# A change to a kernel

A Trainium2 kernel in raw Bass. Each change is traced through the code before it is run; then its result is given, and at the end why.

## The inputs

From the reference program:

~~~python
kernel_name = 'mk_flamingo_gated_d1_seqx_r8_8a0301'
~~~

The reference program's inputs, by name, type and shape:

~~~text
x: float32 [128, 64, 128]
ctx_1024: float32 [128, 64, 128]
g_xattn: float32 [1]
g_ffn: float32 [1]
L0_xattn_W_q: float32 [128, 128]
L0_xattn_b_q: float32 [128]
L0_xattn_W_k: float32 [128, 128]
L0_xattn_b_k: float32 [128]
L0_xattn_W_v: float32 [128, 128]
L0_xattn_b_v: float32 [128]
L0_xattn_W_o: float32 [128, 128]
L0_xattn_b_o: float32 [128]
L0_ffn_w_red: float32 [128, 16]
L0_ffn_wg: float32 [8, 16]
L0_ffn_W1: float32 [8, 128, 256]
L0_ffn_b1: float32 [8, 256]
L0_ffn_W2: float32 [8, 256, 128]
L0_ffn_b2: float32 [8, 128]
~~~

## The kernel

This version passes the check below. Parts that the changes do not touch are left out, as marked.

~~~python
from contextlib import ExitStack
import concourse.bass as bass
from concourse import mybir
ALU = mybir.AluOpType
ACT = mybir.ActivationFunctionType
F32 = mybir.dt.float32
BF16 = mybir.dt.bfloat16
U32 = mybir.dt.uint32
I32 = mybir.dt.int32
AX_X = mybir.AxisListType.X
P = 128
D = 128
H = 16
DK = D // H
S = 64
B = 128
N = B * S
UNIT = P
CU = 4
CT = CU * UNIT
NC_ = N // CT
NU = N // UNIT
# ... lines 23 to 26 left out
EPS = 1e-5
ISC = float(DK) ** -0.5
NE = 8
GD = 16
HID = 256
HH = HID // P
# ... lines 33 to 38 stand in the diff
    with es:
        def sb(name, shape, dt=F32):
            return es.enter_context(nc.sbuf_tensor(name, shape, dt))
        def pb(name, shape, dt=F32):
            return es.enter_context(nc.psum_tensor(name, shape, dt))
        def sem(name):
            return es.enter_context(nc.semaphore(name))
        x_t = x.rearrange("(t two) s d -> (two s) t d", two=2)
        c_t = ctx_in.rearrange("(t two) s d -> (two s) t d", two=2)
        out_rows = out.rearrange("b s d -> (b s) d")
        records = nc.dram_tensor("records", [NT * P, RW], F32, kind="Internal").ap()
        ident = sb("ident", [P, P])
        w16 = sb("w16", [P, 2, G, GH, HR])
        wv = sb("wv", [P, D])
        wo = sb("wo", [P, 2, CJ, D])
        b16 = sb("b16", [P, 2, G])
# ... lines 55 to 61 stand in the diff
        ksum = sb("ksum", [P, 32])
        mhalf = sb("mhalf", [P, CU])
        tri = sb("tri", [P, P], BF16)
# ... lines 65 to 72 stand in the diff
        wred = sb("wred", [P, GD])
        wredT = sb("wredT", [GD, P])
        wgs = sb("wgs", [NE, GD])
        wg2 = sb("wg2", [NE, GD])
        wgn = sb("wgn", [NE, GD])
# ... lines 78 to 84 stand in the diff
        XR = sb("XR", [P, NU, RW])
        X = XR[:, :, 0:D]
        XC = [sb(f"XC{i}", [P, CU, D]) for i in range(2)]
        C = [sb(f"C{i}", [P, CU, D]) for i in range(2)]
        st = sb("st", [P, CU, 6])
# ... lines 90 to 96 stand in the diff
        Q16 = [sb(f"Q16{i}", [P, G, CT]) for i in range(2)]
        qb = sb("qb", [P, G, CT], BF16)
        kT = [sb(f"kT{i}", [P, G, CT]) for i in range(2)]
        kb = sb("kb", [P, G, CT], BF16)
        Kd = [sb(f"Kd{i}", [P, G, GH, CT], BF16) for i in range(2)]
        Qd = [sb(f"Qd{i}", [P, G, GH, CT]) for i in range(2)]
        V = [sb(f"V{i}", [P, CU, H, 32]) for i in range(2)]
        mx = sb("mx", [P, CU, G, GH, HR])
# ... lines 105 to 116 stand in the diff
        w2 = kd0[:, NE * HID:2 * NE * HID].rearrange("p (e m c) -> p e m c", e=NE, m=HH)
        b2r = kd1[:, 0:NE * D].rearrange("p (e c) -> p e c", e=NE)
        qd0 = Qd[0][:, :, :, :].rearrange("p g h t -> p (g h t)")
        rr = [qd0[:, RW * i:RW * i + RW] for i in range(NB)]
        at = RW * NB
        fo = [qd0[:, at + D * i:at + D * i + D] for i in range(NB)]
        at += D * NB
        ft, fx, fxT = ([qd0[:, at + D * (2 * k + i):at + D * (2 * k + i) + D] for i in range(2)] for k in range(3))
        at += 6 * D
        w1s = [qd0[:, at + HID * i:at + HID * i + HID] for i in range(2)]
        at += 2 * HID
        fh = [qd0[:, at + HID * i:at + HID * i + HID].rearrange("p (m t) -> p m t", m=HH) for i in range(2)]
        cmpt = Qd[1][:, 0, 0:2, :].rearrange("p a b -> p (a b)")[:, 0:NT * NE].rearrange("p (t e) -> p t e", e=NE)
        oh = (Qd[1][:, 1, 0, :].bitcast(BF16))[:, 0:NU * NE].rearrange("p (u e) -> p u e", e=NE)
        s2p = [pb(f"s2p{i}", [P, 512]) for i in range(2)]
        s1p = [pb(f"s1p{i}", [P, 512]) for i in range(2)]
        pvp = pb("pvp", [P, 512])
        m0 = pb("m0", [P, 512])
        m1 = pb("m1", [P, 512])
        m2 = pb("m2", [P, 512])
        w_in = sem("w_in")
        memset_done = sem("memset_done")
        x_in = [sem(f"x_in{i}") for i in range(2)]
# ... lines 140 to 153 left out
        xb_ok = sem("xb_ok")
# ... lines 155 to 162 left out
        k_sb = sem("k_sb")
# ... lines 164 to 167 left out
        mx_ok = sem("mx_ok")
        mT_ps = sem("mT_ps")
        s2_ps = sem("s2_ps")
        pt_ok = sem("pt_ok")
        pv_ps = sem("pv_ps")
        rec_ok = sem("rec_ok")
        ot_ok = sem("ot_ok")
        o_ps = sem("o_ps")
        x1_ok = sem("x1_ok")
# ... lines 177 to 181 left out
        wgn_ok = sem("wgn_ok")
        wgT_ok = sem("wgT_ok")
        wc_ok = sem("wc_ok")
        chain = sem("chain")
        pchain = sem("pchain")
        gs1 = sem("gs1")
        g_stat = sem("g_stat")
        g_rstd = sem("g_rstd")
        g_xn = sem("g_xn")
        g_pay = sem("g_pay")
        g_tr = sem("g_tr")
        g_xT = sem("g_xT")
        g_lg = sem("g_lg")
        g_lgv = sem("g_lgv")
        diff_ok = sem("diff_ok")
        ex_ok = sem("ex_ok")
        oh_ok = sem("oh_ok")
        cnt_ps = sem("cnt_ps")
# ... lines 200 to 207 left out
        f_w = sem("f_w")
        f_h = sem("f_h")
        f_g = sem("f_g")
        f_o = sem("f_o")
        f_t = sem("f_t")
        f_out = sem("f_out")
# ... lines 214 to 236 stand in the diff
            with eng.Fori(1, NT // NB, 1) as i:
                for q in range(NB):
                    step(NB * i + q, q, 2, True)
            for k in range(NT, NT + 2):
                step(k, k % NB, 3 if k > NT else 2, False)
        block = es.enter_context(nc.Block())
        @block.sync
        def _(sp):
            sp.wait_ge(memset_done, 1)
            sp.dma_start(wq[:, :], W_q).then_inc(w_in, 16)
            sp.dma_start(wk[:, :], W_k).then_inc(w_in, 16)
            sp.dma_start(wv[:, :], W_v).then_inc(w_in, 16)
            for i, b_ in enumerate((b_q, b_k)):
                sp.dma_start(brow[:, i, :, :, 0:DK], b_.rearrange("(o g h d) -> o g h d", o=1, g=G, h=GH)).then_inc(w_in, 16)
            for b in range(2):
                for j in range(CJ):
                    r = 32 * j + HR * b
                    sp.dma_start(wo[r:r + DK, b], W_o.rearrange("(j g d) n -> j d g n", j=CJ, g=4)[j]).then_inc(w_in, 16)
            sp.dma_start(bv[:, :], b_v.rearrange("(o n) -> o n", o=1).to_broadcast([P, D])).then_inc(w_in, 16)
            sp.dma_start(bo[:, :], b_o.rearrange("(o n) -> o n", o=1).to_broadcast([P, D])).then_inc(w_in, 16)
            sp.dma_start(gx[:, :], g_xattn.rearrange("(o n) -> o n", o=1).to_broadcast([P, 1])).then_inc(w_in, 16)
            sp.dma_start(gf[:, :], g_ffn.rearrange("(o n) -> o n", o=1).to_broadcast([P, 1])).then_inc(w_in, 16)
            sp.dma_start(wred[:, :], w_red).then_inc(w_in, 16)
            sp.dma_start(wgs[:, :], wg).then_inc(w_in, 16)
            sp.dma_start(b1s[:, :], b1.rearrange("e (m p) -> (e m) p", m=HH)).then_inc(w_in, 16)
# ... lines 262 to 268 stand in the diff
                    sp.wait_ge(xb_ok, s + 1)
                    sp.dma_start(XC[p][:, :, :], x_t[:, cu]).then_inc(x_in[p], 16)
                    sp.dma_start(C[p][:, :, :], c_t[:, cu]).then_inc(c_in[p], 16)
                if proj:
                    if isinstance(s, int) and s == 0:
                        sp.wait_ge(memset_done, 2)
                    if not isinstance(s, int) or s >= 2:
                        sp.wait_ge(s1_ps, 2 * CU * (s - 1))
                    sp.wait_ge(kb_ok, 2 * s + 2)
                    for g in range(G):
                        for h in range(GH):
                            r = slice(HR * h, HR * h + DK)
                            sp.dma_start(Kd[p][r, g, h, :], kb[r, g, :]).then_inc(kd_in[p], 16)
            steps(sp, step)
            sp.wait_ge(s1_ps, 2 * NU)
            sp.dma_start(w1[:, :, :], W1.rearrange("e c h -> c e h")).then_inc(we_in, 16)
            for e in range(NE):
                sp.dma_start(w2[:, e], W2.rearrange("e (m p) c -> e p m c", m=HH)[e]).then_inc(we_in, 16)
            sp.dma_start(kd1[:, 0:NE * D],
                         b2.rearrange("(o e) c -> o (e c)", o=1).to_broadcast([P, NE * D])).then_inc(we_in, 16)
            sp.wait_ge(rec_out, 16 * NU)
            sp.wait_ge(g_lgv, NC_)
            def load(i, q):
                if not isinstance(i, int):
                    sp.wait_ge(scat[q], (i - q) * (16 // NB))
                sp.dma_start(rr[q], records[bass.ds(P * i, P), :]).then_inc(r_in[q], 16)
            for q in range(NB):
                load(q, q)
            with sp.Fori(1, NT // NB, 1) as k:
                for q in range(NB):
                    load(NB * k + q, q)
            for q in range(NB):
                sp.wait_ge(scat[q], 16 * (NT // NB))
        @block.gpsimd
        def _(pool):
            nc.gpsimd.memset(brow[:, :, :, :, :], 0.0).then_inc(pool_step, 1)
            nc.gpsimd.memset(one[:, :], 1.0)
            nc.gpsimd.memset(mhalf[:, :], -0.5)
# ... lines 307 to 309 left out
            nc.gpsimd.memset(ident[:, :], 0.0).then_inc(pool_step, 1)
            pool.wait_ge(pool_step, 2)
            nc.gpsimd.affine_select(out=ident[:, :], in_=ident[:, :], compare_op=ALU.not_equal, fill=1.0, base=0,
                                    pattern=[[-1, P]], channel_multiplier=1).then_inc(setup_p, 1)
            nc.gpsimd.memset(V[0][:, :, :, :], 0.0)
            nc.gpsimd.memset(V[1][:, :, :, :], 0.0).then_inc(setup_p, 1)
# ... lines 316 to 330 left out
            nc.gpsimd.iota(tile_i[:, :], pattern=[[1, NT]], base=0, channel_multiplier=0)
            nc.gpsimd.iota(token[:, :], pattern=[[P, NU]], base=0, channel_multiplier=1).then_inc(pchain, 1)
# ... lines 333 to 335 left out
            nc.gpsimd.tensor_copy(tile_no[:, :], tile_i[:, :])
            nc.gpsimd.tensor_copy(XR[:, :, R_ID].bitcast(I32), token[:, :])
            nc.gpsimd.memset(blank[:, R_ID:R_ID + 1].bitcast(I32), N).then_inc(pchain, 1)
            pool.wait_ge(pchain, 2)
            pool.dma_start(records.rearrange("(t p) w -> p t w", p=P),
                           blank[:, :].rearrange("p (o w) -> p o w", o=1).to_broadcast([P, NT, RW])).then_inc(fill_ok, 16)
            pool.wait_ge(nrm_ok, 1)
            nc.gpsimd.tensor_tensor(nrm[:, 1:2], nrm[:, 0:1], nrm[:, 3:4], ALU.pow).then_inc(nrm_ok, 1)
            pool.wait_ge(setup_a, 1)
            pool.wait_ge(w_in, 16 * NW)
            nc.gpsimd.tensor_scalar(tgbo[:, :], bo[:, :], tg[:, 0:1], None, ALU.mult).then_inc(pool_step, 1)
            pool.wait_ge(pool_step, 3)
            def norm(c, p):
                pool.wait_ge(stats, c + 1)
                nc.gpsimd.tensor_tensor(rstd[:, :], ve[:, :], mhalf[:, :], ALU.pow).then_inc(rstd_ok, 1)
                pool.wait_ge(rstd_ok, c + 1)
                if not isinstance(c, int) or c >= 1:
                    pool.wait_ge(xT_ps, c)
                settle(pool)
                for u in range(CU):
                    i = nc.gpsimd.tensor_scalar(xn[:, u, :], XC[p][:, u, :],
                                                mv[:, u, 0:1], rstd[:, u:u + 1], ALU.subtract, ALU.mult)
                i.then_inc(xn_ok, 1)
                for u in range(CU):
# ... lines 360 to 377 stand in the diff
            for u in range(NU):
                nc.gpsimd.indirect_dma_start(out=records, out_offset=bass.IndirectOffsetOnAxis(ap=pos[:, u:u + 1], axis=0),
                                             in_=XR[:, u, :], in_offset=None).then_inc(rec_out, 16)
            def scatter(i, q):
                pool.wait_ge(f_out, i + 1)
                settle(pool)
                nc.gpsimd.indirect_dma_start(
                    out=out_rows, out_offset=bass.IndirectOffsetOnAxis(ap=rr[q][:, R_ID:R_ID + 1].bitcast(U32), axis=0),
# ... lines 386 to 391 left out
        def _(act):
# ... lines 393 to 396 left out
            nc.scalar.activation(b16[:, 1, :], m0[:, G:2 * G], ACT.Copy).then_inc(setup_a, 1)
            act.wait_ge(setup_a, 3)
            nc.scalar.activation(tgf[:, :], gf[:, :], ACT.Tanh).then_inc(setup_a, 1)
            def exp(s, u):
                c = s - 2
                for g in range(G):
                    act.wait_ge(s2_ps, 2 * CU * c + 2 * u + g + 1)
                    if u < 2:
                        if not isinstance(s, int) or s >= 3:
                            act.wait_ge(pv_ps, CU * c + u - 1)
                    else:
# ... lines 408 to 416 stand in the diff
                if attend:
                    exp(s, 0)
                if proj:
                    if not isinstance(s, int) or s >= 1:
                        act.wait_ge(kd_in[1 - p], kd_count(s, p))
                    for g, m in enumerate((m0, m1)):
                        act.wait_ge(k_ps, 2 * s + g + 1)
                        nc.scalar.activation(kb[:, g, :], m[:, :], ACT.Identity, bias=b16[:, 1, g:g + 1]).then_inc(kb_ok, 1)
                if attend:
                    for u in range(1, CU):
                        exp(s, u)
                if proj:
                    for g, m in enumerate((m0, m1)):
                        nc.scalar.activation(kT[p][:, g, :], m[:, :], ACT.Identity, bias=b16[:, 1, g:g + 1]).then_inc(k_sb, 1)
                if peak:
                    if isinstance(s, int) and s == 1:
                        act.wait_ge(hm_ok, 3)
                    act.wait_ge(qm_ok, 2 * s)
                    for h in range(GH):
                        a = nc.scalar.activation(Qd[1 - p][:, 1, h, :], Q16[1 - p][:, 1, :], ACT.Copy, scale=hmask[:, h:h + 1])
                    a.then_inc(qd_a, 1)
                if proj:
                    for g, m in enumerate(s1p):
# ... lines 440 to 463 stand in the diff
                    i, p = k - 1, 1 - q % 2
                    e = act.value_load(eid[0:1, bass.ds(i, 1)], min_val=0, max_val=NE - 1)
                    act.wait_ge(f_h, i + 1)
                    if not isinstance(i, int) or i >= 2:
                        act.wait_ge(f_o, i - 1)
                    for m in range(HH):
                        a = nc.scalar.activation(fh[p][:, m, :], s1p[p][:, P * m:P * m + P], ACT.Gelu,
                                                 bias=b1c[:, bass.ds(e, 1), m])
# ... lines 472 to 474 left out
        def _(dve):
# ... lines 476 to 482 left out
            nc.vector.tensor_copy(w16[:, 0, :, :, 0:DK], wq[:, :].rearrange("p (g h d) -> p g h d", g=G, h=GH))
            nc.vector.tensor_copy(w16[:, 1, :, :, 0:DK], wk[:, :].rearrange("p (g h d) -> p g h d", g=G, h=GH)).then_inc(setup_v, 1)
            def stat(c, p):
                dve.wait_ge(x_in[p], 16 * (c // 2) + 16 if isinstance(c, int) else 8 * (c - p) + 16)
                if not isinstance(c, int) or c >= 1:
                    dve.wait_ge(xn_ok, c)
                for u in range(CU):
                    i = nc.vector.bn_stats(st[:, u, :], XC[p][:, u, :])
                i.then_inc(stat_step, 1)
                dve.wait_ge(stat_step, 2 * c + 1)
                settle(dve)
# ... lines 494 to 497 left out
                nc.vector.tensor_scalar_add(ve[:, :], mv[:, :, 1], EPS).then_inc(stats, 1)
            def peak_of(s, u):
                for g in range(G):
                    dve.wait_ge(s1_ps, 2 * CU * (s - 1) + 2 * u + g + 1)
                    if u == 0 and g == 0 and (not isinstance(s, int) or s >= 2):
                        dve.wait_ge(mT_ps, 2 * s - 2)
                    nc.vector.tensor_reduce(mx[:, u, g, :, DK], s1p[g][:, :].rearrange("p (h k) -> p h k", h=GH),
                                            AX_X, ALU.max).then_inc(mx_ok, 1)
            def norm_of(s, u):
                n = CU * (s - 2) + u
                dve.wait_ge(pv_ps, n + 1)
                nc.vector.reciprocal(rec[:, :], pvp[:, CJ * S:2 * CJ * S]).then_inc(rec_ok, 1)
                dve.wait_ge(rec_ok, n + 1)
                if u >= 2 or not isinstance(s, int) or s >= 3:
                    dve.wait_ge(o_ps, n - 1)
                nc.vector.tensor_tensor(OT[u % 2][:, :, :].rearrange("p g q -> p (g q)"), pvp[:, 0:CJ * S], rec[:, :],
                                        ALU.mult).then_inc(ot_ok, 1)
            def x1_of(s, u):
                n = CU * (s - 2) + u
                dve.wait_ge(o_ps, n + 1)
                dve.wait_ge(xb_ok, s - 1)
                xu = X[:, bass.ds(n, 1), :].rearrange("p o d -> p (o d)")
                nc.vector.scalar_tensor_tensor(out=xu, in0=m2[:, 0:D], scalar=tg[:, 0:1], in1=xu,
                                               op0=ALU.mult, op1=ALU.add).then_inc(x1_ok, 1)
            vc = [0]
            def link(i):
                vc[0] += 1
                i.then_inc(chain, 1)
                dve.wait_ge(chain, vc[0])
            nc.vector.memset(nrm[:, 3:4], 0.5)
            link(nc.vector.tensor_tensor(wg2[:, :], wgs[:, :], wgs[:, :], ALU.mult))
            nc.vector.tensor_reduce(nrm[:, 0:1], wg2[:, :], AX_X, ALU.add).then_inc(nrm_ok, 1)
            dve.wait_ge(nrm_ok, 2)
            link(nc.vector.tensor_scalar_max(nrm[:, 2:3], nrm[:, 1:2], 1e-4))
            link(nc.vector.reciprocal(nrm[:, 0:1], nrm[:, 2:3]))
# ... lines 533 to 549 stand in the diff
                    norm_of(s, 1)
                    x1_of(s, 0)
                if peak:
                    peak_of(s, 2)
                    peak_of(s, 3)
                if proj and (not isinstance(s, int) or s + 1 < NC_):
                    stat(s + 1, 1 - p)
                if attend:
                    norm_of(s, 2)
                    x1_of(s, 1)
                if peak:
                    for g, m in enumerate(s1p):
                        dve.wait_ge(mT_ps, 2 * (s - 1) + g + 1)
                        nc.vector.tensor_tensor(Q16[1 - p][:, g, :], Q16[1 - p][:, g, :], m[:, :],
                                                ALU.subtract).then_inc(qm_ok, 1)
                    dve.wait_ge(qm_ok, 2 * s - 1)
                    if isinstance(s, int) and s == 1:
                        dve.wait_ge(hm_ok, 3)
                    for h in range(GH):
                        i = nc.vector.tensor_scalar(Qd[1 - p][:, 0, h, :], Q16[1 - p][:, 0, :], hmask[:, h:h + 1], None, ALU.mult)
                    i.then_inc(qd_v, 1)
                if attend:
                    norm_of(s, 3)
                    x1_of(s, 2)
                if proj:
# ... lines 575 to 578 left out
                if attend:
                    x1_of(s, 3)
                if proj:
                    dve.wait_ge(v_ps, s + 1)
                    if isinstance(s, int) and s < 2:
                        dve.wait_ge(setup_p, 2)
                    for b in range(2):
                        r = slice(S * b, S * b + S)
                        i = nc.vector.tensor_tensor(
                            V[p][r, :, :, HR * b:HR * b + DK],
# ... lines 589 to 620 stand in the diff
            def wide(ap):
# ... lines 622 to 629 stand in the diff
            link(nc.vector.reciprocal(col(3), col(1)))
            link(nc.vector.tensor_tensor(col(4), col(2), col(3), ALU.mult))
            dve.wait_ge(setup_a, 4)
            nc.vector.tensor_scalar(XR[:, :, R_GATE], col(4), tgf[:, 0:1], None, ALU.mult).then_inc(gate_ok, 1)
            link(nc.vector.tensor_tensor(ky, ex, wide(col(2)), ALU.is_equal))
            link(nc.vector.tensor_tensor(ky, ky, per_expert(rank[:, :]), ALU.mult))
            link(nc.vector.tensor_reduce(col(5), ky, AX_X, ALU.max))
            nc.vector.tensor_tensor(oh[:, :, :], ky, wide(col(5)), ALU.is_equal).then_inc(oh_ok, 1)
            dve.wait_ge(cnt_ps, 2)
            nc.vector.tensor_copy(tot, m1[:, :].rearrange("p (u e) -> p u e", e=NE))
            link(nc.vector.tensor_copy(ta, m1[:, :].rearrange("p (u e) -> p u e", e=NE)))
            a, b, k = ta, tb, 1
            while k < NU:
                nc.vector.tensor_copy(b[:, 0:k, :], a[:, 0:k, :])
                link(nc.vector.tensor_tensor(b[:, k:NU, :], a[:, k:NU, :], a[:, 0:NU - k, :], ALU.add))
                a, b, k = b, a, 2 * k
            tl = lambda n: col(6 + n)[:, 0:NE]
            link(nc.vector.tensor_scalar_add(tl(0).bitcast(I32), a[:, NU - 1, :], float(P - 1)))
            link(nc.vector.tensor_single_scalar(tl(1).bitcast(I32), tl(0).bitcast(I32), 7, ALU.arith_shift_right))
            nc.vector.tensor_copy(tl(2), tl(1).bitcast(I32))
            link(nc.vector.tensor_copy(tl(3), tl(1).bitcast(I32)))
            c, d, k = 3, 4, 1
            while k < NE:
                nc.vector.tensor_copy(tl(d)[:, 0:k], tl(c)[:, 0:k])
                link(nc.vector.tensor_tensor(tl(d)[:, k:NE], tl(c)[:, k:NE], tl(c)[:, 0:NE - k], ALU.add))
                c, d, k = d, c, 2 * k
            link(nc.vector.tensor_tensor(tl(5), tl(c), tl(2), ALU.subtract))
            link(nc.vector.tensor_scalar_mul(tl(5), tl(5), float(P)))
            link(nc.vector.tensor_tensor(b, a, tot, ALU.subtract))
            link(nc.vector.tensor_tensor(b, b, per_expert(tl(5)), ALU.add))
# ... lines 660 to 662 left out
            nc.vector.tensor_copy(pos[:, :], col(1)).then_inc(pos_ok, 1)
# ... lines 664 to 668 left out
            nc.vector.tensor_scalar_min(eid[:, :], cnt, float(NE - 1)).then_inc(eid_ok, 1)
            dve.wait_ge(eid_ok, 1)
            dve.wait_ge(we_in, 16 * (2 + NE))
            def ft_norm(i, q):
# ... lines 673 to 679 left out
                nc.vector.tensor_scalar(fx[p], rr[q][:, 0:D], rr[q][:, R_MEAN:R_MEAN + 1], rr[q][:, R_RSTD:R_RSTD + 1],
                                        ALU.subtract, ALU.mult).then_inc(f_xn, 1)
            def ft_copy(i, q):
# ... lines 683 to 686 left out
                nc.vector.tensor_copy(fxT[p], s2p[p][:, 0:P]).then_inc(f_xT, 1)
            def stage(i, q):
# ... lines 689 to 692 left out
                nc.vector.tensor_copy(w1s[p], w1[:, bass.ds(e, 1), :].rearrange("p o h -> p (o h)")).then_inc(f_w, 1)
            def ft_out(i, q):
# ... lines 695 to 697 left out
                nc.vector.tensor_tensor(ft[p], (m0, m1)[p][:, 0:D], b2r[:, bass.ds(e, 1), :].rearrange("p o c -> p (o c)"),
                                        ALU.add).then_inc(f_t, 1)
# ... lines 700 to 702 left out
                nc.vector.scalar_tensor_tensor(out=fo[q], in0=ft[p], scalar=rr[q][:, R_GATE:R_GATE + 1],
                                               in1=rr[q][:, 0:D], op0=ALU.mult, op1=ALU.add).then_inc(f_out, 1)
# ... lines 705 to 725 left out
        def _(pe):
# ... lines 727 to 733 left out
            nc.tensor.transpose(m1[0:GD, 0:P], wred[:, :], ident[:, :]).then_inc(setup_t, 1)
            pe.wait_ge(wgn_ok, 1)
            nc.tensor.transpose(m2[0:GD, 0:NE], wgn[:, :], ident[0:NE, 0:NE]).then_inc(setup_t, 1)
            pe.wait_ge(wgT_ok, 2)
            nc.tensor.matmul(pvp[:, 0:NE], wredT[:, :], wgT[:, :], start=True, stop=True).then_inc(setup_t, 1)
# ... lines 739 to 741 left out
            def scores2(s, u, p):
                for g in range(G):
                    n = 2 * CU * (s - 2) + 2 * u + g
                    if u or not isinstance(s, int) or s >= 3:
                        pe.wait_ge(pt_ok, n - 1)
                    if u == 0:
                        pe.wait_ge(qd_a if g else qd_v, s - 1)
                    for b in range(2):
                        t = slice(UNIT * u + S * b, UNIT * u + S * b + S)
                        i = nc.tensor.matmul(s2p[g][S * b:S * b + S, :].rearrange("p (h q) -> p h q", h=GH),
                                             kT[p][:, g, t], Qd[p][:, g, :, t], start=True, stop=True)
                    i.then_inc(s2_ps, 1)
            def scores1(s, u, p):
                for g in range(G):
                    n = 2 * CU * (s - 1) + 2 * u + g
                    if u or not isinstance(s, int) or s >= 2:
                        pe.wait_ge(mx_ok, n - 1)
                    for b in range(2):
                        t = slice(UNIT * u + S * b, UNIT * u + S * b + S)
                        i = nc.tensor.matmul(s1p[g][S * b:S * b + S, :].rearrange("p (h q) -> p h q", h=GH),
                                             qb[:, g, t], Kd[p][:, g, :, t], start=True, stop=True)
                    i.then_inc(s1_ps, 1)
            def values(s, u, p):
                n = CU * (s - 2) + u
                pe.wait_ge(pt_ok, 2 * n + 2)
                if u == 0:
                    pe.wait_ge(v_sb, s - 1)
                if u or not isinstance(s, int) or s >= 3:
                    pe.wait_ge(ot_ok, n)
                for j in range(CJ):
                    nc.tensor.matmul(pvp[32 * j:32 * j + 32, CJ * S:2 * CJ * S], ksum[:, :],
                                     PT[u % 2][:, 4 * j:4 * j + 4, :].rearrange("p h q -> p (h q)"),
                                     start=True, stop=False, skip_group_check=True)
                for g in range(4):
                    for j in range(CJ):
                        i = nc.tensor.matmul(pvp[32 * j:32 * j + 32, S * g:S * g + S], V[p][:, u, 4 * j + g, :],
                                             PT[u % 2][:, 4 * j + g, :], start=False, stop=(g == 3), skip_group_check=True)
                i.then_inc(pv_ps, 1)
            def project_out(s, u):
                n = CU * (s - 2) + u
                pe.wait_ge(ot_ok, n + 1)
                if u or not isinstance(s, int) or s > 2:
                    pe.wait_ge(x1_ok, n)
                for g in range(4):
                    for b in range(2):
# ... lines 787 to 793 stand in the diff
                        pe.wait_ge(v_sb, s)
                    for u in range(CU):
                        i = nc.tensor.transpose(m0[:, UNIT * u:UNIT * u + UNIT], xn[:, u, :], ident[:, :])
                    i.then_inc(xT_ps, 1)
                    pe.wait_ge(c_in[p], 16 * (s // 2) + 16 if isinstance(s, int) else 8 * (s - p) + 16)
                    for u in range(CU):
                        i = nc.tensor.transpose(m1[:, UNIT * u:UNIT * u + UNIT], C[p][:, u, :], ident[:, :])
                    i.then_inc(cT_ps, 1)
                if attend:
                    scores2(s, 0, p)
                if peak:
# ... lines 805 to 807 left out
                if proj:
                    pe.wait_ge(xT_sb, s + 1)
                    pe.wait_ge(cT_sb, s + 1)
                    for g, m in enumerate((m0, m1)):
                        nc.tensor.matmul(m[:, :], w16[:, 1, g].rearrange("p h r -> p (h r)"), cT[:, :], start=True,
                                         stop=True).then_inc(k_ps, 1)
                if attend:
                    scores2(s, 1, p)
                    values(s, 0, p)
                if peak:
                    scores1(s, 1, 1 - p)
                if attend:
# ... lines 820 to 822 left out
                if peak:
                    scores1(s, 2, 1 - p)
                if attend:
                    scores2(s, 3, p)
                if peak:
                    scores1(s, 3, 1 - p)
                if attend:
                    values(s, 2, p)
                    project_out(s, 1)
                if peak:
                    pe.wait_ge(mx_ok, 2 * CU * s)
                    for g, m in enumerate(s1p):
                        for u in range(CU):
                            i = nc.tensor.transpose(m[:, UNIT * u:UNIT * u + UNIT],
                                                    mx[:, u, g].rearrange("p h r -> p (h r)"), ident[:, :])
                        i.then_inc(mT_ps, 1)
                if attend:
                    values(s, 3, p)
                if proj:
                    for g, m in enumerate(s1p):
                        if peak:
# ... lines 844 to 849 stand in the diff
                    pe.wait_ge(k_sb, 2 * s + 2)
                    for u in range(CU):
                        i = nc.tensor.matmul(m0[:, D * u:D * u + D], cT[:, UNIT * u:UNIT * u + UNIT], wv[:, :],
                                             start=(u == 0), stop=(u == CU - 1), skip_group_check=True)
# ... lines 854 to 883 stand in the diff
            pe.wait_ge(eid_ok, 1)
            pe.wait_ge(we_in, 16 * (2 + NE))
            def tstep(k, q, head, tail):
                p = q % 2
                if tail:
                    pe.wait_ge(f_xn, k + 1)
                    if not isinstance(k, int) or k >= 2:
                        pe.wait_ge(f_xT, k - 1)
                    nc.tensor.transpose(s2p[p][:, 0:P], fx[p], ident[:, :]).then_inc(f_tr, 1)
                if head >= 1 and (tail or k == NT):
# ... lines 894 to 896 left out
                    if not isinstance(i, int) or i >= 2:
                        pe.wait_ge(f_g, i - 1)
                    for m in range(HH):
                        j = nc.tensor.matmul(s1p[r][:, P * m:P * m + P], w1s[r][:, P * m:P * m + P], fxT[r],
                                             start=(m == 0), stop=(m == HH - 1), skip_group_check=True)
                    j.then_inc(f_h, 1)
                if head >= 2:
                    i = k - 2
                    e = pe.value_load(eid[0:1, bass.ds(i, 1)], min_val=0, max_val=NE - 1)
                    pe.wait_ge(f_g, i + 1)
                    if not isinstance(i, int) or i >= 2:
                        pe.wait_ge(f_t, i - 1)
                    for m in range(HH):
                        j = nc.tensor.matmul((m0, m1)[p][:, 0:D], fh[p][:, m, :],
                                             w2[:, bass.ds(e, 1), m, :].rearrange("p o c -> p (o c)"),
                                             start=(m == 0), stop=(m == HH - 1))
# ... lines 913 to 932 left out
~~~

## The check

Each version is built for the chip and then run in the instruction-level simulator with its race detector on. The run must end, and the outputs must be finite and agree with the reference within bounds. A version can fail by a data race, a semaphore race, a deadlock, NaN or inf, wrong values, a read of memory that it has not written, or a refusal by the build. The simulator fills memory that was never written with NaN and refuses most reads of bytes that still belong to an earlier tile. The race detector takes semaphore waits and drains, with what follows from them, as order. Queue order serves between TensorE's matmuls and transposes, except in the row-tile case below; on another engine it does not order a compute instruction's write after an earlier compute instruction's read, whatever the distance. It also counts as data races, when nothing orders them, two engines on one PSUM bank and 32-partition quadrant, reads included; two matmuls from different row tiles of one tiling mode into one bank and quadrant; and two Pool instructions in which different Q7 cores both read or both write the same 16 partitions, the cores being counted from each operand's start partition. A wait on an engine's compute instruction covers its earlier compute instructions. Most reads of SBUF or PSUM bytes last written under another tensor's name are refused, padding included.

## Change 1, to the kernel above

~~~diff
--- before.py
+++ after.py
@@ -33,6 +33,7 @@
 NT = N // P + NE
 RW = D + 4
 R_RSTD, R_MEAN, R_GATE, R_ID = D, D + 1, D + 2, D + 3
+GL = 2 * D
 NB = 8
 def gated_block(nc, x, ctx_in, g_xattn, g_ffn, W_q, b_q, W_k, b_k, W_v, b_v, W_o, b_o, w_red, wg, W1, b1, W2, b2, out):
     es = ExitStack()
@@ -55,7 +56,6 @@
         hmask = sb("hmask", [P, GH])
         one = sb("one", [1, 1])
         bv = sb("bv", [P, D])
-        bo = sb("bo", [P, D])
         tgbo = sb("tgbo", [P, D])
         gx = sb("gx", [P, 1])
         tg = sb("tg", [P, 1])
@@ -65,8 +65,6 @@
         ones = sb("ones", [P, P], BF16)
         rank = sb("rank", [P, NE])
         tile_no = sb("tile_no", [P, NT])
-        tile_i = sb("tile_i", [P, NT], I32)
-        token = sb("token", [P, NU], I32)
         blank = sb("blank", [P, RW])
         tgf = sb("tgf", [P, 1])
         gf = sb("gf", [P, 1])
@@ -78,7 +76,6 @@
         wgT = sb("wgT", [GD, NE])
         nrm = sb("nrm", [NE, 4])
         wc = sb("wc", [P, NE])
-        b1s = sb("b1s", [NE * HH, P])
         b1c = sb("b1c", [P, NE, HH])
         eid = sb("eid", [P, NT], I32)
         pos = sb("pos", [P, NU], U32)
@@ -90,7 +87,12 @@
         mv = sb("mv", [P, CU, 2])
         ve = sb("ve", [P, CU])
         rstd = sb("rstd", [P, CU])
-        shift = sb("shift", [P, CU])
+        gst = sb("gst", [P, CU, 6])
+        gmv = sb("gmv", [P, CU, 2])
+        gve = sb("gve", [P, CU])
+        grstd = sb("grstd", [P, CU])
+        wmean = sb("wmean", [GD, 2])
+        lg = sb("lg", [P, NU, NE])
         xn = sb("xn", [P, CU, D])
         xT = sb("xT", [P, CT])
         cT = sb("cT", [P, CT])
@@ -105,12 +107,13 @@
         PT = [sb(f"PT{i}", [P, H, S]) for i in range(2)]
         rec = sb("rec", [P, CJ * S])
         OT = [sb(f"OT{i}", [P, CJ, S]) for i in range(2)]
-        lg, ex, ky, ta = (V[0][:, i].rearrange("p h r -> p (h r)").rearrange("p (u e) -> p u e", e=NE) for i in range(CU))
+        ex, ky, ta, _ = (V[0][:, i].rearrange("p h r -> p (h r)").rearrange("p (u e) -> p u e", e=NE) for i in range(CU))
         tb, pf, tot, cmpb = (V[1][:, i].rearrange("p h r -> p (h r)").rearrange("p (u e) -> p u e", e=NE) for i in range(CU))
-        wq, wk = (PT[0][:, 2 * i:2 * i + 2, :].rearrange("p h q -> p (h q)") for i in range(2))
+        wq, wk, bo, b1s = (PT[0][:, 2 * i:2 * i + 2, :].rearrange("p h q -> p (h q)") for i in range(4))
+        b1s = b1s[0:NE * HH, :]
+        tile_i, token = eid, pos[:, :].bitcast(I32)
         brow = PT[1][0:1, 0:2 * P // 32, :].rearrange("p h q -> p (h q)").rearrange("p (i g h r) -> p i g h r", i=2, g=G, h=GH)
         small = PT[0][:, :, :].rearrange("p h q -> p (h q)")
-        gT = [xT, cT]
         kd0 = Kd[0][:, :, :, :].rearrange("p g h t -> p (g h t)").bitcast(F32)
         kd1 = Kd[1][:, :, :, :].rearrange("p g h t -> p (g h t)").bitcast(F32)
         w1 = kd0[:, 0:NE * HID].rearrange("p (e h) -> p e h", e=NE)
@@ -214,23 +217,19 @@
         scat = [sem(f"scat{i}") for i in range(NB)]
         NW = 5 + 2 * CJ + 3 + 4
         def steps(eng, step):
+            def at(s):
+                step(s, s % 2, s < NC_, 1 <= s <= NC_, 2 <= s <= NC_ + 1, s >= 3)
             for s in range(4):
-                step(s, s % 2, s < NC_, s >= 1, s >= 2)
+                at(s)
             with eng.Fori(2, NC_ // 2 - 1, 1) as i:
                 for p in range(2):
-                    step(2 * i + p, p, True, True, True)
-            for s in range(NC_ - 2, NC_ + 2):
-                step(s, s % 2, s < NC_, s < NC_ + 1, True)
+                    step(2 * i + p, p, True, True, True, True)
+            for s in range(NC_ - 2, NC_ + 3):
+                at(s)
         def settle(eng):
             eng.sem_inc(passed, 1)
         def kd_count(s, p):
             return 256 * ((s + 1) // 2) if isinstance(s, int) else 128 * (s + p)
-        def pairs(eng, step):
-            for p in range(2):
-                step(p, p)
-            with eng.Fori(1, NC_ // 2, 1) as i:
-                for p in range(2):
-                    step(2 * i + p, p)
         def tiles(eng, step):
             for k in range(NB):
                 step(k, k, min(k, 2), True)
@@ -262,7 +261,7 @@
             for c in range(2):
                 sp.dma_start(XC[c][:, :, :], x_t[:, CU * c:CU * c + CU]).then_inc(x_in[c], 16)
                 sp.dma_start(C[c][:, :, :], c_t[:, CU * c:CU * c + CU]).then_inc(c_in[c], 16)
-            def step(s, p, proj, peak, attend):
+            def step(s, p, proj, peak, attend, gate):
                 if not isinstance(s, int) or s + 2 < NC_:
                     sp.wait_ge(cT_ps, s + 1)
                     cu = bass.ds(CU * (s + 2), CU)
@@ -360,18 +359,20 @@
                     i = nc.gpsimd.tensor_tensor(X[:, bass.ds(CU * c + u, 1), :].rearrange("p o d -> p (o d)"),
                                                 XC[p][:, u, :], tgbo[:, :], ALU.add)
                 i.then_inc(xb_ok, 1)
-            pairs(pool, norm)
-            def gate_norm(c, p):
+            norm(0, 0)
+            def gate_norm(c):
                 pool.wait_ge(g_stat, c + 1)
-                nc.gpsimd.tensor_tensor(rstd[:, :], ve[:, :], mhalf[:, :], ALU.pow).then_inc(g_rstd, 1)
+                nc.gpsimd.tensor_tensor(grstd[:, :], gve[:, :], mhalf[:, :], ALU.pow).then_inc(g_rstd, 1)
                 pool.wait_ge(g_rstd, c + 1)
-                nc.gpsimd.tensor_tensor(shift[:, :], mv[:, :, 0], rstd[:, :], ALU.mult)
-                nc.gpsimd.tensor_copy(XR[:, bass.ds(CU * c, CU), R_MEAN], mv[:, :, 0])
-                nc.gpsimd.tensor_copy(XR[:, bass.ds(CU * c, CU), R_RSTD], rstd[:, :]).then_inc(g_pay, 1)
-                pool.wait_ge(g_pay, 2 * c + 1)
                 settle(pool)
-                nc.gpsimd.tensor_scalar(shift[:, :], shift[:, :], -1.0, None, ALU.mult).then_inc(g_pay, 1)
-            pairs(pool, gate_norm)
+                nc.gpsimd.tensor_copy(XR[:, bass.ds(CU * c, CU), R_MEAN], gmv[:, :, 0])
+                nc.gpsimd.tensor_copy(XR[:, bass.ds(CU * c, CU), R_RSTD], grstd[:, :]).then_inc(g_pay, 1)
+            def step(s, p, proj, peak, attend, gate):
+                if gate:
+                    gate_norm(s - 3)
+                if proj and (not isinstance(s, int) or s + 1 < NC_):
+                    norm(s + 1, 1 - p)
+            steps(pool, step)
             pool.wait_ge(fill_ok, 16)
             pool.wait_ge(pos_ok, 1)
             pool.wait_ge(gate_ok, 1)
@@ -408,9 +409,11 @@
                         act.wait_ge(pv_ps, CU * c + u - 1)
                     nc.scalar.activation(PT[u % 2][:, GH * g:GH * g + GH, :], s2p[g][:, :].rearrange("p (h q) -> p h q", h=GH),
                                          ACT.Exp).then_inc(pt_ok, 1)
-            def step(s, p, proj, peak, attend):
+            def step(s, p, proj, peak, attend, gate):
                 if proj:
                     act.wait_ge(xT_ps, s + 1)
+                    if not isinstance(s, int) or s >= 4:
+                        act.wait_ge(g_lg, s - 3)
                     nc.scalar.activation(xT[:, :], m0[:, :], ACT.Copy).then_inc(xT_sb, 1)
                     act.wait_ge(cT_ps, s + 1)
                     nc.scalar.activation(cT[:, :], m1[:, :], ACT.Copy).then_inc(cT_sb, 1)
@@ -440,24 +443,12 @@
                         act.wait_ge(q_ps, 2 * s + g + 1)
                         nc.scalar.activation(Q16[p][:, g, :], m[:, :], ACT.Identity, bias=b16[:, 0, g:g + 1],
                                              scale=ISC).then_inc(q_sb, 1)
+                if gate:
+                    act.wait_ge(g_tr, s - 2)
+                    nc.scalar.activation(xT[:, :], m1[:, :], ACT.Copy).then_inc(g_xT, 1)
             steps(act, step)
-            def gate_xn(c, p):
-                act.wait_ge(g_pay, 2 * c + 2)
-                if not isinstance(c, int) or c >= 1:
-                    act.wait_ge(g_tr, c)
-                for u in range(CU):
-                    i = nc.scalar.activation(xn[:, u, :], X[:, bass.ds(CU * c + u, 1), :].rearrange("p o d -> p (o d)"),
-                                             ACT.Identity, bias=shift[:, u:u + 1], scale=rstd[:, u:u + 1])
-                i.then_inc(g_xn, 1)
-            def gate_copy(c, p):
-                gate_xn(c, p)
-                act.wait_ge(g_tr, c + 1)
-                if not isinstance(c, int) or c >= 2:
-                    act.wait_ge(g_lg, c - 1)
-                nc.scalar.activation(gT[p][:, :], s2p[p][:, :], ACT.Copy).then_inc(g_xT, 1)
-            pairs(act, gate_copy)
             act.wait_ge(diff_ok, 1)
-            nc.scalar.activation(ex, lg, ACT.Exp).then_inc(ex_ok, 1)
+            nc.scalar.activation(ex, lg[:, :, :], ACT.Exp).then_inc(ex_ok, 1)
             act.wait_ge(eid_ok, 1)
             def tstep(k, q, head, tail):
                 if head >= 1 and (tail or k == NT):
@@ -533,17 +524,42 @@
             nc.vector.tensor_scalar(wgn[:, :], wgs[:, :], nrm[:, 0:1], None, ALU.mult).then_inc(wgn_ok, 1)
             dve.wait_ge(setup_t, 2)
             nc.vector.tensor_copy(b1c[:, :, :].rearrange("p e m -> p (e m)"), s1p[0][:, 0:NE * HH])
-            nc.vector.tensor_copy(wredT[:, :], m1[0:GD, 0:P]).then_inc(wgT_ok, 1)
+            link(nc.vector.tensor_copy(wredT[:, :], m1[0:GD, 0:P]))
+            link(nc.vector.tensor_reduce(wmean[:, 0:1], wredT[:, :], AX_X, ALU.add))
+            link(nc.vector.tensor_scalar_mul(wmean[:, 1:2], wmean[:, 0:1], 1.0 / D))
+            nc.vector.tensor_scalar(wredT[:, :], wredT[:, :], wmean[:, 1:2], None, ALU.subtract).then_inc(wgT_ok, 1)
             dve.wait_ge(setup_t, 3)
             nc.vector.tensor_copy(wgT[:, :], m2[0:GD, 0:NE]).then_inc(wgT_ok, 1)
             dve.wait_ge(setup_t, 4)
             nc.vector.tensor_copy(wc[:, :], pvp[:, 0:NE]).then_inc(wc_ok, 1)
+            def gate_stat(c):
+                dve.wait_ge(x1_ok, CU * c + CU)
+                if not isinstance(c, int) or c >= 1:
+                    dve.wait_ge(g_pay, c)
+                for u in range(CU):
+                    i = nc.vector.bn_stats(gst[:, u, :], X[:, bass.ds(CU * c + u, 1), :].rearrange("p o d -> p (o d)"))
+                i.then_inc(gs1, 1)
+                dve.wait_ge(gs1, 2 * c + 1)
+                settle(dve)
+                for u in range(CU):
+                    i = nc.vector.bn_aggr(gmv[:, u, :], gst[:, u, :])
+                i.then_inc(gs1, 1)
+                dve.wait_ge(gs1, 2 * c + 2)
+                nc.vector.tensor_scalar_add(gve[:, :], gmv[:, :, 1], EPS).then_inc(g_stat, 1)
+            def gate_keep(c):
+                dve.wait_ge(g_lg, c + 1)
+                dve.wait_ge(g_pay, c + 1)
+                cu = bass.ds(CU * c, CU)
+                nc.vector.tensor_tensor(lg[:, cu, :], m2[:, GL:GL + CU * NE].rearrange("p (u e) -> p u e", e=NE),
+                                        XR[:, cu, R_RSTD:R_RSTD + 1].to_broadcast([P, CU, NE]), ALU.mult).then_inc(g_lgv, 1)
             stat(0, 0)
-            def step(s, p, proj, peak, attend):
+            def step(s, p, proj, peak, attend, gate):
                 if peak:
                     peak_of(s, 0)
                 if attend:
                     norm_of(s, 0)
+                if gate:
+                    gate_stat(s - 3)
                 if peak:
                     peak_of(s, 1)
                 if attend:
@@ -589,32 +605,9 @@
                             m0[r, :].rearrange("p (u h d) -> p u h d", u=CU, h=H),
                             bv[r, :].rearrange("p (o h d) -> p o h d", o=1, h=H).to_broadcast([S, CU, H, DK]), ALU.add)
                     i.then_inc(v_sb, 1)
+                if gate:
+                    gate_keep(s - 3)
             steps(dve, step)
-            def gate_stat(c, p):
-                if not isinstance(c, int) or c >= 1:
-                    dve.wait_ge(g_xn, c)
-                else:
-                    dve.wait_ge(x1_ok, NU)
-                for u in range(CU):
-                    i = nc.vector.bn_stats(st[:, u, :], X[:, bass.ds(CU * c + u, 1), :].rearrange("p o d -> p (o d)"))
-                i.then_inc(gs1, 1)
-                dve.wait_ge(gs1, 2 * c + 1)
-                settle(dve)
-                for u in range(CU):
-                    i = nc.vector.bn_aggr(mv[:, u, :], st[:, u, :])
-                i.then_inc(gs1, 1)
-                dve.wait_ge(gs1, 2 * c + 2)
-                nc.vector.tensor_scalar_add(ve[:, :], mv[:, :, 1], EPS).then_inc(g_stat, 1)
-            def gate_keep(c, p):
-                dve.wait_ge(g_lg, c + 1)
-                nc.vector.tensor_copy(lg[:, bass.ds(CU * c, CU), :],
-                                      s1p[p][:, 0:CU * NE].rearrange("p (u e) -> p u e", e=NE)).then_inc(g_lgv, 1)
-            def gate(c, p):
-                gate_stat(c, p)
-                if not isinstance(c, int) or c >= 1:
-                    gate_keep(c - 1, 1 - p)
-            pairs(dve, gate)
-            gate_keep(NC_ - 1, 1)
             dve.wait_ge(g_lgv, NC_)
             def col(a, n=1):
                 return small[:, a * NU:a * NU + n * NU]
@@ -622,8 +615,8 @@
                 return ap.rearrange("p (u o) -> p u o", o=1).to_broadcast([P, NU, NE])
             def per_expert(ap):
                 return ap.rearrange("p (o e) -> p o e", o=1).to_broadcast([P, NU, NE])
-            link(nc.vector.tensor_reduce(col(0), lg, AX_X, ALU.max))
-            nc.vector.tensor_tensor(lg, lg, wide(col(0)), ALU.subtract).then_inc(diff_ok, 1)
+            link(nc.vector.tensor_reduce(col(0), lg[:, :, :], AX_X, ALU.max))
+            nc.vector.tensor_tensor(lg[:, :, :], lg[:, :, :], wide(col(0)), ALU.subtract).then_inc(diff_ok, 1)
             dve.wait_ge(ex_ok, 1)
             nc.vector.tensor_reduce(col(1), ex, AX_X, ALU.add)
             link(nc.vector.tensor_reduce(col(2), ex, AX_X, ALU.max))
@@ -787,7 +780,7 @@
                         i = nc.tensor.matmul(m2[S * b:S * b + S, 0:D], OT[u % 2][:, g, :], wo[:, b, g, :],
                                              start=(g == 0), stop=(g == 3), skip_group_check=True)
                 i.then_inc(o_ps, 1)
-            def step(s, p, proj, peak, attend):
+            def step(s, p, proj, peak, attend, gate):
                 if proj:
                     pe.wait_ge(xn_ok, s + 1)
                     if not isinstance(s, int) or s >= 1:
@@ -844,6 +837,14 @@
                             pe.wait_ge(qm_ok, 2 * (s - 1) + g + 1)
                         nc.tensor.matmul(m[:, :], w16[:, 0, g].rearrange("p h r -> p (h r)"), xT[:, :], start=True,
                                          stop=True).then_inc(q_ps, 1)
+                if gate:
+                    if proj:
+                        pe.wait_ge(k_sb, 2 * s + 2)
+                    pe.wait_ge(x1_ok, CU * (s - 2))
+                    for u in range(CU):
+                        i = nc.tensor.transpose(m1[:, UNIT * u:UNIT * u + UNIT],
+                                                X[:, bass.ds(CU * (s - 3) + u, 1), :].rearrange("p o d -> p (o d)"), ident[:, :])
+                    i.then_inc(g_tr, 1)
                 if attend:
                     project_out(s, 2)
                 if proj:
@@ -854,30 +855,15 @@
                     i.then_inc(v_ps, 1)
                 if attend:
                     project_out(s, 3)
+                if gate:
+                    pe.wait_ge(g_xT, s - 2)
+                    if not isinstance(s, int) or s >= 4:
+                        pe.wait_ge(g_lgv, s - 3)
+                    for u in range(CU):
+                        i = nc.tensor.matmul(m2[:, GL + NE * u:GL + NE * u + NE], xT[:, UNIT * u:UNIT * u + UNIT], wc[:, :],
+                                             start=True, stop=True, skip_group_check=True)
+                    i.then_inc(g_lg, 1)
             steps(pe, step)
-            def gate_logits(c, p):
-                pe.wait_ge(g_xT, c + 1)
-                if isinstance(c, int) and c < 2:
-                    pe.wait_ge(mx_ok, 2 * NU)
-                else:
-                    pe.wait_ge(g_lgv, c - 1)
-                for u in range(CU):
-                    i = nc.tensor.matmul(s1p[p][:, NE * u:NE * u + NE], gT[p][:, UNIT * u:UNIT * u + UNIT], wc[:, :],
-                                         start=(u == 0), stop=(u == CU - 1), skip_group_check=True)
-                i.then_inc(g_lg, 1)
-            def gate_tr(c, p):
-                pe.wait_ge(g_xn, c + 1)
-                if isinstance(c, int) and c < 2:
-                    pe.wait_ge(pt_ok, 2 * NU)
-                else:
-                    pe.wait_ge(g_xT, c - 1)
-                for u in range(CU):
-                    i = nc.tensor.transpose(s2p[p][:, UNIT * u:UNIT * u + UNIT], xn[:, u, :], ident[:, :])
-                i.then_inc(g_tr, 1)
-                if not isinstance(c, int) or c >= 1:
-                    gate_logits(c - 1, 1 - p)
-            pairs(pe, gate_tr)
-            gate_logits(NC_ - 1, 1)
             pe.wait_ge(oh_ok, 1)
             nc.tensor.matmul(m0[:, :], tri[:, :], oh[:, :, :].rearrange("p u e -> p (u e)"), start=True, stop=True).then_inc(cnt_ps, 1)
             nc.tensor.matmul(m1[:, :], ones[:, :], oh[:, :, :].rearrange("p u e -> p (u e)"), start=True, stop=True).then_inc(cnt_ps, 1)
~~~

### Trace

1. The diff, in order.
- `GL = 2 * D` = 256, a column offset for `m2`.
- `bo`, `b1s`, `tile_i`, `token` lose their own tensors and become views of `PT[0]`, `eid`, `pos`.
- `shift` and `gT` go; `gst`, `gmv`, `gve`, `grstd`, `wmean`, `lg` are added. `ex`, `ky`, `ta` move to slots 0 to 2 of `V[0]`.
- `steps` gains a `gate` flag and a step NC_+2; `pairs` goes.
- Pool: `norm` and `gate_norm` run inside `steps`.
- ACT: a `g_lg` wait before the `xT` copy, and a gate copy `m1` -> `xT`.
- DVE: `wredT` is centred; `gate_stat` and `gate_keep` move into the steps.
- PE: gate transposes of `X` into `m1`; logits into `m2[:, 256:288]`.

2. Trips. N = 8192, CT = 512, so NC_ = 16 and NU = 64. The static steps are 0..3, the loop runs i = 2..6, giving s = 4..13, then 14..18. `gate` holds for s = 3..18, giving c = 0..15. At s = 18, proj, peak and attend are all false. Every chunk is gated once.

3. Are the setup aliases safe? `PT[0]` has 1024 words per partition and four views take 4 x 128. `bo` is written by DMA under the `PT[0]` name, and Pool waits `w_in` before reading it. Pool's `tgbo` instruction is covered by `pool.wait_ge(pool_step, 3)`, which stands before `norm(0, 0)` and its `xn_ok`. The first exp on `PT[0]` waits `s2_ps`, downstream of that. `b1s` is read by an early PE transpose (its line is left out), and `s2_ps` comes later on PE. Closed.

4. `tile_i` is int32 `eid` and `token` is `pos` viewed as int32. Pool writes them by iota and reads them before `pool.wait_ge(pchain, 2)`. DVE writes `pos` and `eid` only after all steps, which depend on later Pool work. The widths NT and NU match.

5. Is the gate arithmetic unchanged? Subtracting the mean over d of each `wredT` row makes X·wc equal (X − mean)·W. `gate_keep` multiplies by R_RSTD. The chain copy, reduce, scale, subtract is linked at each read, and PE waits `wgT_ok` 2 for the result. `wmean` columns are written before they are read. The values agree.

6. Pool and DVE buffers: `gate_stat(c)` waits `x1_ok` 4c+4; at s = 3 that is 4, met by step 2. It waits `g_pay` c before rewriting `gst`, `gmv` and `gve`. Pool reads `gmv` after `g_stat` c+1 and `grstd` after `g_rstd` c+1. `gate_keep` waits `g_pay` c+1 before reading R_RSTD. Separate names keep `mv` and `rstd` free for `norm`. Pool operands are all in SBUF.

7. Is there a cycle? Pool in step s needs `g_stat` s-2, which DVE supplies in the same step s after `norm_of(s, 0)`. Those need exp and score work of step s, whose `xn` input came from Pool's step s-1. Then `norm(s+1)` needs `stat(s+1)`, which DVE reaches later without `g_pay` s-2; `gate_keep` stands after it. At s = 18 PE needs `x1_ok` 64, given in step 17. No cycle appears.

8. `xT` and `m1` in step 3: PE issues the q matmuls reading `xT`, waits `k_sb` 8 (ACT has left `m1`) and `x1_ok` 4, transposes, and raises `g_tr` to 1. ACT waits `g_tr` 1, and a wait on that PE instruction covers the q matmuls, so overwriting `xT` is ordered. The next projection's `xT` copy waits `g_lg` s-3, which at s = 4 is 1. PE's `g_xT` wait precedes the next write of `m1`. Both closed.

9. `m2` data and bits: project_out writes columns 0..127 and gate writes 256..287, all inside the 512-word bank. The gate's `start=True` clears the bank's bits, but the four-matmul groups of `project_out(s, 3)` have already been issued and completed their accumulation in TensorE order. No group is open, so no sum is damaged.

10. Is the `m2` bank free of other engines when the logits are written? Take s = 3. `project_out(3, 3)` has n = 7 and raises `o_ps` to 8. DVE then runs `x1_of(3, 3)`: `dve.wait_ge(o_ps, n + 1)` = 8, reading `m2[:, 0:D]` over all 128 partitions and raising `x1_ok` to 8. On PE the gate block follows immediately: `pe.wait_ge(g_xT, s - 2)` = 1, with no `g_lgv` wait at s = 3, then matmuls into `m2[:, GL + NE * u...]`, also 128 partitions.

11. Does `g_xT` carry that read indirectly? ACT's copy waits `g_tr` 1, raised by PE before `project_out(3, 2)`, itself behind only `x1_ok` 4. The last x1 wait in `project_out(3, 3)` is `x1_ok` 7, covering n = 6. Nothing on ACT waits for DVE's x1 of n = 7. No edge joins that read and the logits write in either direction.

12. A middle step, s = 8: the extra wait is `g_lgv` 5, raised by `gate_keep(4)` in step 7, before `x1_of(8, 3)` on DVE. It cannot cover n = 27. The gap recurs at every s from 3 to 17. Only s = 18 has no attend read. The columns are disjoint, yet the Trainium skill's PSUM page makes the hazard one of bank and quadrant, not address, and the check counts it so.

13. The reverse side: `gate_keep(s-3)` reads `m2`, then `project_out(s+1, 0)` writes it. PE waits `ot_ok` n+1, a DVE instruction issued after `gate_keep`, which covers it. That side closes.

14. Forecast: setup aliases, arithmetic, space pressure and the wait graph show no earlier fault. The unordered pair in `m2`, PE logits against DVE's `x1_of(s, 3)`, exists on every schedule from step 3, so the race detector should report a PSUM bank conflict.

Verdict before the run: it fails with a data race (chance of passing: 4 in 100).

### Result

The version was refused by the build.

~~~text
AssertionError: a register-held lhsT / LDWEIGHTS address is not supported with float32 operands
  line 718, in gated_block: @block.tensor
  line 866, in _: steps(pe, step)
  line 226, in steps: step(2 * i + p, p, True, True, True, True)
  line 845, in step: i = nc.tensor.transpose(m1[:, UNIT * u:UNIT * u + UNIT],
~~~

## Trying a fix

The build refuses the gate transpose at line 845, reached through `steps` at line 226. A transpose takes its data as `lhsT`; here that is float32 `X[:, bass.ds(CU * (s - 3) + u, 1), :]`, and inside the `Fori` `s` is held in a register. Change 1 dropped the static `xn` source. One repair is a fixed-address copy of the chunk. SBUF is likely almost full, so a free buffer serves: row 0 of `Q16[1 - p]` is dead from `qd_v` = s until ACT's q write in step s + 1. DVE can fill it and signal the idle `g_xn`. No other printed stationary operand in the steps has a register address. Steps 10 to 12 hold separately: the logits in bank `m2` must wait for `x1_ok` = CU * (s - 1) whenever `attend` is true.

~~~diff
--- before.py
+++ after.py
@@ -585,4 +585,9 @@
                         i = nc.vector.tensor_scalar(Qd[1 - p][:, 0, h, :], Q16[1 - p][:, 0, :], hmask[:, h:h + 1], None, ALU.mult)
                     i.then_inc(qd_v, 1)
+                if gate:
+                    if peak:
+                        dve.wait_ge(qd_v, s)
+                    nc.vector.tensor_copy(Q16[1 - p][:, 0, :].rearrange("p (u d) -> p u d", u=CU),
+                                          X[:, bass.ds(CU * (s - 3), CU), :]).then_inc(g_xn, 1)
                 if attend:
                     norm_of(s, 3)
@@ -841,8 +846,8 @@
                     if proj:
                         pe.wait_ge(k_sb, 2 * s + 2)
-                    pe.wait_ge(x1_ok, CU * (s - 2))
+                    pe.wait_ge(g_xn, s - 2)
                     for u in range(CU):
                         i = nc.tensor.transpose(m1[:, UNIT * u:UNIT * u + UNIT],
-                                                X[:, bass.ds(CU * (s - 3) + u, 1), :].rearrange("p o d -> p (o d)"), ident[:, :])
+                                                Q16[1 - p][:, 0, UNIT * u:UNIT * u + UNIT], ident[:, :])
                     i.then_inc(g_tr, 1)
                 if attend:
@@ -858,4 +863,6 @@
                 if gate:
                     pe.wait_ge(g_xT, s - 2)
+                    if attend:
+                        pe.wait_ge(x1_ok, CU * (s - 1))
                     if not isinstance(s, int) or s >= 4:
                         pe.wait_ge(g_lgv, s - 3)
~~~

The stationary address becomes static and no memory is added. ACT's `g_tr` wait ends each step before `Q16` is rewritten, and DVE's `g_lg` wait in `gate_keep` covers the last transposes before its next copy. DVE raises `g_xn` from work PE issued earlier, and `x1_of(s, 3)` needs only `project_out(s, 3)`, so no cycle appears. The `x1_ok` wait closes the `m2` race. Left-out uses of `Q16` and faults behind the refusal remain the risk. Chance of passing: 77 in 100.

The patched version passed the check.

The run confirms that the three hunks together pass; the patched version was not run on a chip. The fixed-address copy cures the refusal. The `x1_ok` wait follows from the printed waits, but no run tested it alone. The patch gives up PE's direct read of `X`, adds a DVE copy per chunk, and ends the overlap of the logits with `x1_of(s, 3)`. ACT could perhaps fill the same buffer under matching waits; that was not run. The try says that `x1_of(s, 3)` needs only `project_out(s, 3)`. It also waits `xb_ok` s - 1 and stands behind DVE's earlier work of the step, part of it in left-out lines; the printed part of that needs nothing that PE issues after the new wait.

## Why change 1 failed

The rule that decides the case is the builder's: a float32 stationary operand needs an address fixed at build time. Steps 0 to 3 take Python integers, so `step(3, ...)` is not what is refused.

The kernel before the change transposed `xn[:, u, :]`, whose address is fixed. There ACT read `X` at the register-held offset, and the rule does not concern ACT.

On a chip. The build refuses this version, so no program exists and nothing reaches a chip.

The trace in hindsight. Step 8 took up the `m1` transposes, checked only waits and buffer reuse, and closed. Step 2 had set out the loop with s = 4..13, and step 12 ran s = 8 as if it were a plain number. Nowhere was it asked what `bass.ds(CU * (s - 3) + u, 1)` becomes when `s` comes from `Fori`. The only check of what an engine may take as operand was Pool's, in step 6.

The printed code held a clue. FFN matmuls take `w2[:, bass.ds(e, 1), m, :]` directly as the moving operand, whereas the stationary `w1` is first copied by DVE into the fixed `w1s[p]`. Step 14's "no earlier fault" is therefore false: the build comes before the race detector.

Step 11 also slips on a count. `project_out(3, 1)` comes before the gate transposes on PE and waits `x1_ok` 5, so they are not behind only `x1_ok` 4. That still does not cover n = 7, so the slip does not change step 11's conclusion.

The `m2` pair of steps 10 to 12 still follows from the printed waits, but no run showed it. The patched version does not have it: its PE waits `x1_ok` 8 at s = 3 before the logits, which covers DVE's read for n = 7.

To carry over. When a PE transpose or matmul is moved into a `Fori` body or given a new source, check whether its stationary operand is float32 and whether its address is held in a register, be it a loop's or one filled by `value_load`. Tracing an integer trip hides this.
